# A change to a kernel

A Trainium2 kernel in raw Bass. Each change is traced through the code before it is run; then its result is given, and at the end why.

## The inputs

From the reference program:

~~~python
kernel_name = 'mk_decoder_postln_d4_seqx_r8_6f4fea'
~~~

The reference program's inputs, by name, type and shape:

~~~text
x: float32 [16, 128, 256]
ctx_2048: float32 [16, 128, 256]
mask_BxSxS2_ff0: float32 [16, 128, 128]
L0_attn_Wq: float32 [256, 2048]
L0_attn_Wk: float32 [256, 2048]
L0_attn_Wv: float32 [256, 2048]
L0_attn_Wa: float32 [256, 16]
L0_attn_ba: float32 [16]
L0_attn_Wb: float32 [256, 16]
L0_attn_bb: float32 [16]
L0_attn_Wg: float32 [256, 2048]
L0_attn_Wo: float32 [2048, 256]
L0_attn_qconv_w: float32 [2048, 1, 4]
L0_attn_qconv_b: float32 [2048]
L0_attn_kconv_w: float32 [2048, 1, 4]
L0_attn_kconv_b: float32 [2048]
L0_attn_vconv_w: float32 [2048, 1, 4]
L0_attn_vconv_b: float32 [2048]
L0_attn_ln_g: float32 [128]
L0_attn_ln_b: float32 [128]
L0_xattn_Wq: float32 [256, 256]
L0_xattn_bq: float32 [256]
L0_xattn_Wk: float32 [256, 256]
L0_xattn_bk: float32 [256]
L0_xattn_Wv: float32 [256, 256]
L0_xattn_bv: float32 [256]
L0_ffn_ln_gamma: float32 [256]
L0_ffn_ln_beta: float32 [256]
L0_ffn_spline_bases: float32 [64, 4, 16]
L0_ffn_spline_slopes: float32 [64, 4, 16]
L0_ffn_output_scale: float32 [64]
L1_attn_W_Q: float32 [16, 256, 16]
L1_attn_W_K: float32 [16, 256, 16]
L1_attn_W_V: float32 [16, 256, 16]
L1_attn_W_G: float32 [256, 256]
L1_attn_W_O: float32 [256, 256]
L1_attn_gn_weight: float32 [256]
L1_attn_gn_bias: float32 [256]
L1_xattn_wq: float32 [256, 256]
L1_xattn_bq: float32 [256]
L1_xattn_wkv: float32 [512, 256]
L1_xattn_bkv: float32 [512]
L1_xattn_wp: float32 [256, 256]
L1_xattn_bp: float32 [256]
L1_ffn_wq_gate: int32 [704, 256]
L1_ffn_s_gate: float32 [704]
L1_ffn_wq_up: int32 [704, 256]
L1_ffn_s_up: float32 [704]
L1_ffn_wq_down: int32 [256, 704]
L1_ffn_s_down: float32 [256]
L2_attn_w_q_down: float32 [192, 256]
L2_attn_q_norm_w: float32 [192]
L2_attn_w_q_up: float32 [3072, 192]
L2_attn_w_kv_down: float32 [128, 256]
L2_attn_kv_norm_w: float32 [64]
L2_attn_w_kv_up: float32 [4096, 64]
L2_attn_w_o: float32 [256, 2048]
L2_ffn_W_g: float32 [1024, 256]
L2_ffn_W_u: float32 [1024, 256]
L2_ffn_W_d: float32 [256, 1024]
L3_attn_W_in: float32 [8512, 256]
L3_attn_conv_w: float32 [4352, 1, 4]
L3_attn_conv_b: float32 [4352]
L3_attn_dt_bias: float32 [64]
L3_attn_A_log: float32 [64]
L3_attn_D_param: float32 [64]
L3_attn_norm_w: float32 [4096]
L3_attn_W_out: float32 [256, 4096]
L3_xattn_gamma: float32 []
L3_ffn_W1: float32 [1024, 256]
L3_ffn_B1: float32 [1024]
L3_ffn_W2: float32 [256, 1024]
L3_ffn_B2: float32 [256]
~~~

## The kernel

This version passes the check below. Parts that the changes do not touch are left out, as marked.

~~~python
from contextlib import ExitStack
import numpy as np
import concourse.bass as bass
from concourse import mybir
F32 = mybir.dt.float32
BF16 = mybir.dt.bfloat16
I32 = mybir.dt.int32
ALU = mybir.AluOpType
ACT = mybir.ActivationFunctionType
AX = mybir.AxisListType
NB = 16
T = 128
D = 256
TOK = NB * T
# ... lines 15 to 18 left out
        self.sem, self.base, self.total, self.seen = sem, base, total, 0
    def at(self, n):
        assert 0 < n <= self.total, (n, self.total)
        return self.sem, self.base + n
# ... lines 23 to 28 left out
        self.sem, self.n = sem, 0
# ... lines 30 to 33 left out
def bc(ap, n, inner=False):
    if inner:
        return ap.unsqueeze(2).broadcast_to([ap.shape[0], ap.shape[1], n])
    return ap.unsqueeze(1).broadcast_to([ap.shape[0], n, ap.shape[1]])
def g4(ap):
    return ap.rearrange("p (b t) -> p b t", b=4)
def blk(j, n=128):
    return slice(n * j, n * j + n)
# ... lines 42 to 48 left out
        self.ident = self.at("ident", [128, 128], F32)
        self.identb = self.at("identb", [128, 128], BF16)
        self.negf = self.at("negf", [128, 128], F32)
        self.neg = self.at("neg", [128, 128], BF16)
        self.tril = self.at("trilT", [128, 128], F32)
        self.ones = self.at("ones", [128, 128], F32)
        self.R = self.at("R", [128, 4, D], F32)
        self.st = self.at("st", [128, 4, 12], F32)
        self.rsq = self.at("rsq", [128, 16], F32)
        self.free0 = self.low
        self.ps = ctx.enter_context(nc.psum_tensor("ps", [128, 8, 512], F32))
        sem = lambda name: ctx.enter_context(nc.semaphore(name))
# ... lines 61 to 66 left out
        self.own = {e: sem("own_" + e) for e in ("scalar", "vector", "gpsimd")}
        self.room = {}
    def at(self, name, shape, dt, off=None):
        size = int(np.prod(shape[1:])) * (2 if dt == BF16 else 4)
        size = -(-size // 32) * 32
        if off is None:
            if self.low < self.hole[1] and self.low + size > self.hole[0]:
                self.low = self.hole[1]
            off, self.low = self.low, self.low + size
        self.names += 1
        assert off + size <= 229360, (name, off + size)
        return self.nc.alloc_sbuf_tensor_at(f"{name}_{self.names}", list(shape), dt, offset=off)
# ... lines 79 to 84 left out
        sem, base = spare.pop(0) if spare else (self.ctx.enter_context(self.nc.semaphore(f"{engine}_{name}")), 0)
# ... lines 86 to 89 left out
    def bank(self, n):
        return self.ps[:, n, :]
# ... lines 92 to 137 left out
    def rsqrt(self, dve, own, x, eps, w, scale=None):
# ... lines 139 to 156 left out
        for j, (row, ready) in enumerate(rows):
# ... lines 158 to 165 left out
    def norm_vector(self, dve, own, n, g, sums, R=None):
        R = R or self.R
# ... lines 168 to 202 left out
        for to, of in pairs:
# ... lines 204 to 215 left out
class Delta(Stage):
# ... lines 217 to 223 left out
        self.wv, self.wg, self.wo = c.sets(6, "dwv", 2, 128), c.sets(6, "dwg", 2, 128), c.sets(6, "dwo", D)
        self.id32 = c.f32("did", 32, 32)
        at, self.first, self.batch = 0, [], []
# ... lines 227 to 232 left out
    def load(self, sp):
        c, i = self.c, self.ins
        cols = lambda n, h: i[f"L0_attn_W{n}"].rearrange("(c p) n -> p c n", p=128)[:, :, blk(h)]
# ... lines 236 to 243 left out
        for t in range(-4, self.U + self.LAG):
# ... lines 245 to 261 left out
            if 0 <= n < self.U:
# ... lines 263 to 266 left out
                for k in range(4):
                    to = self.Nd[m % 2, n - self.first[m], :, k, :, :].rearrange("b s t -> s b t")
# ... lines 269 to 287 left out
    def blocks_in(self, sp, v):
# ... lines 289 to 291 left out
        for k in range(4):
            of = self.TTd[m % 2, v - self.first[m], :, k, :, :].rearrange("b c t -> c b t")
            sp.dma_start(g4(self.TT[v % 4][blk(k, 32), :])[:, :, blk(k, 32)], of).then_inc(self.t_sem[v % 4], 16)
        for k in range(3):
            of = self.Td[m % 2, v - self.first[m], :, k, :, :].rearrange("b t c -> t b c")
# ... lines 297 to 299 left out
        self.col = c.f32("dcol", NB, 3, 16)
        self.hl, self.one = c.f32("dhl", 2), c.f32("done", 128)
        self.S3 = c.at("dS3", [96, TOK], BF16)
        self.sel = c.at("dsel", [96, 16], BF16)
# ... lines 304 to 309 left out
        self.KQ, self.E, self.V, self.W = c.sets(2, "dKQ", 4, 2, 128), c.sets(2, "dE", 4, 132), c.sets(2, "dV", 512), c.sets(2, "dW", 512)
        self.G, self.O, self.L, self.GO = c.sets(2, "dG", 512), c.sets(2, "dO", 512), c.f32("dL", 512), c.f32("dGO", 512)
        self.TT, self.T, self.X = c.sets(4, "dTT", 512), c.sets(4, "dT", 4, 64), c.sets(2, "dX", 4, 64)
# ... lines 313 to 315 left out
        self.A, self.B1, self.cum, self.Bt = over("dA", 13, F32), over("dB1", 13, F32, 2048), over("dcum", 12, F32), over("dBt", 12, F32, 2048)
        self.hi, self.mid, self.lo = (over("d" + n, 11, BF16, 1024 * k) for k, n in enumerate(("hi", "mid", "lo")))
        t, s, v, p = ((lambda name, n, e=e: self.sig(e, name, n)) for e in ("tensor", "scalar", "vector", "gpsimd"))
        self.ab_mm, self.ab_tr = t("ab", 1), t("ab_turned", 1)
        self.abs_, self.beta, self.soft = s("abs", 1), s("beta", 1), s("softplus", 1)
        self.cummed, self.cols, self.split, self.ready = v("cum", 1), v("cols", 1), v("split", 4), v("ready", 1)
        self.blank = p("blank", 1)
        self.kp, self.qp, self.vp, self.gp, self.eb = t("k", U), t("q", U), t("v", U), t("gate", U), t("decay", U)
        self.sc, self.vt, self.x32, self.y32, self.x64, self.y64 = t("score", 2 * U), t("v_turned", U), t("x32", U), t("y32", U), t("x64", U), t("y64", U)
# ... lines 325 to 327 left out
        self.wc, self.os, self.gt, self.ex = s("w", U), s("o", U), s("gate", U), s("exp", U)
        self.dk, self.dq, self.dv, self.sk, self.sq, self.sv = v("k", U), v("q", U), v("v", U), v("k_silu", U), v("q_silu", U), v("v_silu", U)
        self.nr, self.on, self.go, self.summed = v("scores", 2 * U), v("o", U), v("gated", U), v("summed", 4)
# ... lines 331 to 340 left out
    def tensor(self, pe):
        c, bank, room = self.c, self.c.bank, self.c.room
# ... lines 343 to 359 left out
        room[2] = room[3] = self.cummed.at(1)
        room[4] = room[5] = self.cols.at(1)
        pe.wait_ge(*self.blank.at(1))
        for step, u, r, g, h in self.order():
# ... lines 364 to 391 left out
            elif step == "x32":
                pe.wait_ge(*room[7])
                pe.wait_ge(self.dma[11 + u % 4], 112 * (u // 4 + 1))
                for b in range(4):
                    for k in range(2):
                        lo, hi = blk(2 * k, 32), blk(2 * k + 1, 32)
# ... lines 398 to 400 left out
            elif step == "y32":
                pe.wait_ge(*self.xc32.at(u + 1))
                TT = g4(self.TT[u % 4][:, :])
                for b in range(4):
                    for k in range(2):
                        lo, hi = blk(2 * k, 32), blk(2 * k + 1, 32)
                        pe.matmul(bank(7)[lo, 128 + 32 * b:160 + 32 * b], self.X[s][hi, b, 0:32], TT[hi, b, hi], start=True, stop=True,
                                  tile_position=(64 * k + 32, 64 * k))
                    lo, hi = blk(0, 32), blk(1, 32)
                    t = pe.matmul(bank(7)[hi, 256 + 32 * b:288 + 32 * b], TT[hi, b, hi], self.X[s][hi, b, 0:32], start=True, stop=True,
                                  tile_position=(32, 32))
                t.then_inc(*self.y32.up)
            elif step == "x64":
                pe.wait_ge(*self.yc32.at(u + 1))
                lo, hi = blk(0, 64), blk(1, 64)
# ... lines 416 to 418 left out
            elif step == "y64":
                pe.wait_ge(*self.xc64.at(u + 1))
                lo, hi, TT = blk(0, 64), blk(1, 64), g4(self.TT[u % 4][:, :])
# ... lines 422 to 468 left out
    def scalar(self, act, own):
        c, bank, small = self.c, self.c.bank, self.small
# ... lines 471 to 480 left out
        for step, u, r, g, h in self.order():
# ... lines 482 to 523 left out
            elif step == "y32":
                act.wait_ge(*self.y32.at(u + 1))
                TT, p = g4(self.TT[u % 4][:, :]), bank(7).rearrange("p (i b n) -> p i b n", i=4, b=4)
                for k in range(2):
                    lo, hi = blk(2 * k, 32), blk(2 * k + 1, 32)
# ... lines 529 to 554 left out
    def vector(self, dve, own):
        c, bank, col, small = self.c, self.c.bank, self.col, self.small
        C1 = 128.0 ** -0.5 / 2
        def then(ins):
            dve.wait_ge(own.sem, own(ins))
# ... lines 560 to 585 left out
        to = lambda n: col[:, :, n, :].rearrange("p (g j) h -> p g j h", j=4)
# ... lines 587 to 592 left out
        def taps(p, acc, k, done):
            acc, p = g4(acc[:, :]), g4(p)
# ... lines 595 to 602 left out
        for step, u, r, g, h in self.order():
# ... lines 604 to 668 left out
    def gpsimd(self, pool, own):
        def then(ins):
            pool.wait_ge(own.sem, own(ins))
# ... lines 672 to 678 left out
        for m, n in enumerate(self.BATCHES):
# ... lines 680 to 685 left out
            for s in range(1, 31):
                part = tmp[:, 0:(31 - s) * s].rearrange("p (t c) -> p t c", c=s)
# ... lines 688 to 706 left out
        self.qk, self.vp, self.sc, self.pt, self.o = t("qk", 16), t("v", 8), t("s", 4), t("pt", 4), t("o", 4)
        self.qkc, self.ex, self.ptc = s("qk", 16), s("exp", 4), s("pt", 4)
# ... lines 709 to 715 left out
        c, bank, room = self.c, self.c.bank, self.c.room
        pe.wait_ge(self.dma[0], 64)
        for step, g, s in self.order():
# ... lines 719 to 759 left out
        c, bank = self.c, self.c.bank
        self.before(act)
        act.wait_ge(self.dma[0], 64)
        for step, g, s in self.order():
# ... lines 764 to 783 left out
        c, bank = self.c, self.c.bank
        self.before(dve)
        dve.wait_ge(self.dma[0], 64)
        for step, g, s in self.order():
# ... lines 788 to 808 left out
class Spline(Stage):
# ... lines 810 to 847 left out
        c, bank, room = self.c, self.c.bank, self.c.room
        self.before(pe)
        for step, g, s in self.order():
# ... lines 851 to 876 left out
        c, bank = self.c, self.c.bank
# ... lines 878 to 880 left out
        for step, g, s in self.order():
# ... lines 882 to 894 left out
    def vector(self, dve, own):
        c, bank, run, BIG = self.c, self.c.bank, self.run, self.BIG
# ... lines 897 to 901 left out
        def then(ins):
            dve.wait_ge(own.sem, own(ins))
        for step, g, s in self.order():
# ... lines 905 to 947 left out
            elif step in ("look", "close"):
# ... lines 949 to 952 left out
                mn, mx, sc = (GT[:, :, n:n + 1].rearrange("p b n -> p (b n)") for n in (129, 130, 128))
# ... lines 954 to 988 left out
        for step, g, s in self.order():
# ... lines 990 to 1008 left out
        self.head, self.rp, self.dm = c.f32("rhead", 8), c.f32("rrp", 2, T), c.f32("rdm", 16, T)
# ... lines 1010 to 1025 left out
        self.pj, self.vg, self.sc, self.o, self.yt = t("qk", 32), t("vg", 16), t("s", 64), t("o", 16), t("y", 16)
        self.gt, self.wo = t("gt", 8), t("wo", 4)
# ... lines 1028 to 1030 left out
        self.qe, self.gp = p("qe", 16), p("norm", 4)
# ... lines 1032 to 1052 left out
        c, bank, room = self.c, self.c.bank, self.c.room
        pe.wait_ge(self.dma[0], 96)
        for step, u, k in self.order():
# ... lines 1056 to 1122 left out
        c, bank = self.c, self.c.bank
        self.before(act)
        for step, u, k in self.order():
# ... lines 1126 to 1147 left out
        c, bank = self.c, self.c.bank
        self.before(dve)
        dve.wait_ge(self.dma[0], 96)
        def then(ins):
            dve.wait_ge(own.sem, own(ins))
        for step, u, k in self.order():
# ... lines 1154 to 1209 left out
        for step, u, k in self.order():
# ... lines 1211 to 1219 left out
class Cross(Stage):
# ... lines 1221 to 1235 left out
        self.wT, self.kb, self.qb, self.row, self.ws = c.f32("xwT", 2, 512), c.f32("xkb", 2, 2), c.f32("xqb", 2, 2), c.f32("xrow", 2), c.f32("xws", 12)
# ... lines 1237 to 1239 left out
        self.E, self.Y, self.MX, self.rc = c.sets(2, "xE", 4, 4, T), c.sets(2, "xY", 3, T), c.sets(2, "xMX", 2, T), c.sets(2, "xrc", 16)
# ... lines 1241 to 1243 left out
        self.sc, self.sh, self.tr, self.o, self.yt, self.otr, self.wo = (
            t("scores", 16), t("largest", 16), t("turned", 32), t("o", 16), t("y", 16), t("ot", 8), t("wo", 4))
        self.wtc, self.ctc, self.kc, self.vk, self.xtc, self.qc = s("w", 2), s("c", 8), s("k", 8), s("v", 8), s("x", 8), s("q", 8)
        self.ex, self.yc, self.otc = s("exp", 32), s("y", 16), s("ot", 8)
# ... lines 1248 to 1250 left out
    def order(self):
# ... lines 1252 to 1254 left out
        for n, part in enumerate(shared(0)):
# ... lines 1256 to 1259 left out
        for t in range(NB + 9):
# ... lines 1261 to 1265 left out
            for step, u, n in (("t", t - 1, 0), ("s", t, 0), ("o", t - 2, 0), ("t", t - 1, 1), ("o", t - 2, 1), ("a", 0, 0), ("sh", t, 0), ("b", 0, 0),
                               ("y", t - 2, 0)):
                if step in ("a", "b"):
                    part = a if step == "a" else b
# ... lines 1270 to 1278 left out
    def scales(self, dve, own, out, x, s):
        n = x.shape[1]
        am, sc, rc = s[:, 0:n], s[:, n:2 * n], s[:, 2 * n:3 * n]
        dve.wait_ge(own.sem, own(dve.tensor_reduce(am, x, AX.X, ALU.max, apply_absolute_value=True)))
# ... lines 1283 to 1294 left out
        c, room = self.c, self.c.room
# ... lines 1296 to 1307 left out
    def tensor(self, pe):
        c, bank, room = self.c, self.c.bank, self.c.room
        self.before(pe)
        pe.wait_ge(self.dma[0], 128)
        for step, u, k in self.order():
# ... lines 1313 to 1383 left out
            elif step == "o":
# ... lines 1385 to 1388 left out
                for i in range(2):
                    for e in range(2):
                        for r in range(4):
                            E = self.E[y][:, r, 2 * i + e, :]
# ... lines 1393 to 1424 left out
        c, bank = self.c, self.c.bank
        self.before(act)
        act.wait_ge(self.dma[0], 128)
        for step, u, k in self.order():
# ... lines 1429 to 1480 left out
        c, bank = self.c, self.c.bank
        self.before(dve)
        dve.wait_ge(self.dma[0], 128)
        for step, u, k in self.order():
# ... lines 1485 to 1547 left out
        for step, u, k in self.order():
# ... lines 1549 to 1669 left out
        def then(ins):
            pool.wait_ge(own.sem, own(ins))
# ... lines 1672 to 1675 left out
class Latent(Stage):
# ... lines 1677 to 1728 left out
    TURNS = ((0, 128), (128, 64), (192, 128))
    def tensor(self, pe):
# ... lines 1731 to 1733 left out
        for step, g, u, e in self.order():
            s, gs, pr = u % 4, g % 2, u % 8
            if step == "a":
                n, i = divmod(g, 2)
                rows = 64 if i else 128
# ... lines 1739 to 1761 left out
            elif step in ("tr0", "tr1", "tr2"):
                i = int(step[2])
                lo, n = self.TURNS[i]
# ... lines 1765 to 1829 left out
    def scalar(self, act, own):
# ... lines 1831 to 1834 left out
        for step, g, u, e in self.order():
            s, gs = u % 4, g % 2
            if step == "a":
                n, i = divmod(g, 2)
                rows = 64 if i else 128
# ... lines 1840 to 1842 left out
            elif step == "b":
                act.wait_ge(*self.bm.at(g + 1))
                act.activation(self.B[:, blk(g, 2), :], bank(2 + g).rearrange("p (q n) -> p q n", q=2), ACT.Copy,
                               scale=self.nw[:, 2:3]).then_inc(*self.bcs.up)
# ... lines 1847 to 1892 left out
    def vector(self, dve, own):
# ... lines 1894 to 1896 left out
        def then(ins):
            dve.wait_ge(own.sem, own(ins))
        for step, g, u, e in self.order():
# ... lines 1900 to 1924 left out
            elif step == "sw":
                dve.wait_ge(*self.up.at(3 * u + 1))
                if u >= 4:
                    dve.wait_ge(*self.acc.at(u - 3))
                dve.tensor_tensor(g4(self.M2[s][:, :]), g4(bank(2)), bc(self.cs[:, 1, :], 4), ALU.mult).then_inc(*self.m2.up)
            elif step == "q":
                rot = blk(e, 64)
                dve.wait_ge(*self.up.at(3 * u + e + 2))
                if u >= 4:
                    dve.wait_ge(*self.sc.at(2 * u - 8 + e + 1))
# ... lines 1935 to 1938 left out
            elif step == "s":
                me = self.m[s][:, e, :]
                dve.wait_ge(*self.sc.at(2 * u + e + 1))
                then(dve.tensor_reduce(me[:, 0:4], g4(bank(4)), AX.X, ALU.max, negate=True))
                dve.tensor_scalar(me[:, 0:4], me[:, 0:4], self.SC, None, ALU.mult).then_inc(*self.mx.up)
                dve.wait_ge(*self.ex.at(2 * u + e + 1))
                if u >= 4:
                    dve.wait_ge(*self.pn.at(2 * u - 8 + e + 1))
                dve.reciprocal(me[:, 8:12], me[:, 4:8]).then_inc(*self.rc.up)
# ... lines 1948 to 1952 left out
            elif step == "close":
                dve.wait_ge(*self.acc.at(u + 1))
# ... lines 1955 to 1957 left out
    def gpsimd(self, pool, own):
        self.before(pool)
        for step, g, u, e in self.order():
            if step == "s":
                pool.wait_ge(*self.rc.at(2 * u + e + 1))
                P = self.P[u % 4][:, e, :, :]
                pool.tensor_tensor(P, P, bc(self.m[u % 4][:, e, 8:12], 128, True), ALU.mult).then_inc(*self.pn.up)
class Channels(Stage):
# ... lines 1966 to 1973 left out
    def load(self, sp):
# ... lines 1975 to 1977 left out
        part = lambda g: (self.ctx[:, blk(g, 4), :], ctx[:, blk(g, 4), :])
# ... lines 1979 to 2007 left out
    def tensor(self, pe):
        c, bank, room = self.c, self.c.bank, self.c.room
        self.before(pe)
        for step, b, k in self.order():
# ... lines 2012 to 2020 left out
            elif step == "s":
# ... lines 2022 to 2030 left out
                t.then_inc(*self.sc.up)
# ... lines 2032 to 2053 left out
            elif step == "o":
                if k == 0:
                    pe.wait_ge(*room[6])
                    pe.wait_ge(*self.ve.at(b + 1))
                    pe.wait_ge(*self.ex.at(4 * b + 4))
# ... lines 2059 to 2071 left out
    def scalar(self, act, own):
        c, bank = self.c, self.c.bank
        self.before(act)
        for step, b, k in self.order():
            y = b % 2
            if step == "vt":
# ... lines 2078 to 2080 left out
                act.copy(self.V[y][:, :, :], bank(7)[:, 0:256].rearrange("p (n c) -> p n c", n=2)).then_inc(*self.vk.up)
            elif step == "t":
# ... lines 2083 to 2088 left out
                a.then_inc(*self.ex.up)
            elif step == "turn":
                c.turn_scalar(act, self.n, b, (7, 7))
    def vector(self, dve, own):
# ... lines 2093 to 2102 left out
        for step, b, k in self.order():
            x, y = b % 3, b % 2
            g, j = divmod(b, 4)
            if step == "s":
                dve.wait_ge(*self.sc.at(2 * b + k + 1))
# ... lines 2108 to 2124 left out
            elif step == "rm":
                dve.wait_ge(own.sem, recip)
                p, R = bank(6)[:, 0:256], self.R[g % 2][:, j, :]
# ... lines 2128 to 2133 left out
                dve.tensor_tensor(R, R, c.X[:, b, :], ALU.add).then_inc(*self.sum.up)
# ... lines 2135 to 2168 left out
class Ternary(Stage):
# ... lines 2170 to 2253 left out
    def scalar(self, act, own):
# ... lines 2255 to 2260 left out
        for step, u, h in self.order():
            g, b = divmod(u, 4)
            if step == "qt":
# ... lines 2264 to 2266 left out
                act.copy(self.QT[u % 2][:, :, :], bank(4).bitcast(BF16).rearrange("p (i t) -> p i t", i=2)).then_inc(*self.qtc.up)
            elif step == "gu":
# ... lines 2269 to 2272 left out
                act.activation(self.G[h][:, :], bank(2 * h), ACT.Silu, scale=self.m[g % 2][:, 8 + b:9 + b]).then_inc(*self.gs.up)
            elif step == "pt" and h == 0:
# ... lines 2275 to 2277 left out
                act.copy(self.PT[u % 2][:, 0:4, :].rearrange("p n t -> p (n t)"), bank(4)).then_inc(*self.pca.up)
            elif step == "turn":
                c.turn_scalar(act, self.n, u, (6, 7))
    def vector(self, dve, own):
        c, bank = self.c, self.c.bank
        def then(ins):
            dve.wait_ge(own.sem, own(ins))
        for step, u, h in self.order():
            g, b = divmod(u, 4)
            if step == "prep":
# ... lines 2288 to 2296 left out
                then(dve.tensor_reduce(m[:, 0:4], XN[:, :, :], AX.X, ALU.max, apply_absolute_value=True))
                if u >= 2:
                    dve.wait_ge(*self.gs.at(8 * u - 8))
                then(dve.reciprocal(m[:, 8:12], m[:, 0:4]))
                then(dve.tensor_scalar(m[:, 4:8], m[:, 8:12], 127.0, None, ALU.mult))
                dve.reciprocal(m[:, 8:12], m[:, 4:8]).then_inc(*self.iv.up)
# ... lines 2303 to 2305 left out
                then(dve.tensor_scalar(XN[:, :, :], XN[:, :, :], MAGIC, 127.0, ALU.subtract, ALU.min))
# ... lines 2307 to 2322 left out
            elif step == "close":
                dve.wait_ge(*self.dw.at(4 * u + 4))
                sums = [own(dve.tensor_tensor(c.R[:, x, :], bank(6 + x // 2)[:, blk(x % 2, 256)], c.X[:, 4 * u + x, :], ALU.add))
                        for x in range(4)]
                c.norm_vector(dve, own, self.n, u, sums)
class Scan(Stage):
    PLACE, REST, EARLY, LOADS = 71296, 0, True, 3
    def weights(self):
        c = self.c
        self.w, self.wo = c.f32("min", 2, 8512), c.f32("mwo", 32, D)
        self.cw, self.s, self.h = c.f32("mcw", 34, 4), c.f32("ms", 98), c.f32("mh", 2)
    def load(self, sp):
# ... lines 2335 to 2337 left out
        self.fetch(sp, 0, (self.w[:, :, 8192:8512], win[:, :, 8192:8512]), (self.cw[:, :, :], i["m_cw"]), (self.s[:, :], i["m_s"]),
                   (self.h[0:64, :], i["m_h"]), (self.h[64:128, :], i["m_h"]))
        self.fetch(sp, 1, (self.w[:, :, 0:4096], win[:, :, 0:4096]), (self.w[:, :, 4096:8192], win[:, :, 4096:8192]))
# ... lines 2341 to 2347 stand in the diff
        self.E = c.sets(4, "mE", 2, 512)
        self.seq = [(0, 32), (0, 33)]
        for g in range(4):
# ... lines 2351 to 2362 stand in the diff
        self.zs, self.cv, self.xs, self.cb, self.m1, self.xd, self.ys = (
            v("z", 128), v("conv", 136), v("silu", 136), v("cb", 4), v("m", 128), v("xd", 128), v("y", 128))
        self.sq0, self.m0, self.sqa = p("sq0", 4), p("m", 128), p("sq", 128)
    def order(self):
        seq, units = self.seq, self.units_before
        for t in range(len(seq) + 6):
            for step, q in (("z", t), ("e0", t - 1), ("x", t), ("e1", t - 1), ("acc", t - 3), ("tr", t - 1), ("x2", t), ("y", t - 2),
                            ("close", t - 3), ("turn", t - 5)):
# ... lines 2371 to 2380 stand in the diff
        c, bank, room = self.c, self.c.bank, self.c.room
        self.before(pe)
        pe.wait_ge(self.dma[0], 80)
        for n in range(2):
            pe.wait_ge(*room[n])
# ... lines 2386 to 2405 stand in the diff
            elif step == "x":
                pe.wait_ge(*room[3])
                self.columns(pe, bank(3), self.w[:, :, 4096 + 128 * i:4224 + 128 * i], g).then_inc(*self.xm.up)
                room[3] = self.cv.at(q + 1)
            elif step == "cb":
                pe.wait_ge(*room[4])
                pe.wait_ge(*self.xs.at(q + 1))
                for j in range(4):
# ... lines 2414 to 2428 stand in the diff
                for j in range(4):
                    t = pe.transpose(bank(6)[:, blk(j)], self.acc[s][:, blk(j)], c.ident[:, :])
                t.then_inc(*self.tr.up)
                room[6] = self.xd.at(u + 1)
            elif step == "y":
# ... lines 2434 to 2437 left out
                for j in range(4):
                    for e in range(2):
                        t = pe.matmul(bank(7)[blk(e, 64), blk(j)], self.tn[s][:, 128 * j + 64 * e:128 * j + 64 * e + 64],
                                      self.E[s][:, e, blk(j)], start=True, stop=True)
                t.then_inc(*self.y.up)
                room[7] = self.ys.at(u + 1)
            elif step == "acc":
                pe.wait_ge(*self.ys.at(u + 1))
                if u == 0:
                    pe.wait_ge(*self.won.at(1))
# ... lines 2448 to 2450 left out
                for j in range(4):
                    t = pe.matmul(bank(j // 2)[:, blk(j % 2, 256)], self.acc[s][:, blk(j)], self.wo[:, i, :],
                                  start=i == 0 and j % 2 == 0, stop=i == 31 and j % 2 == 1, skip_group_check=True)
                t.then_inc(*self.accd.up)
                if i == 31:
                    room[0] = room[1] = self.summed.at(g + 1)
            elif step == "close":
                pe.wait_ge(*room[6])
                pe.wait_ge(*self.sqa.at(u + 1))
                for j in range(4):
                    t = pe.matmul(bank(6)[:, j:j + 1], self.SQ[g % 2][:, blk(j)], c.ones[:, 0:1], start=True, stop=True)
                t.then_inc(*self.sm.up)
                room[6] = self.summed.at(g + 1)
# ... lines 2464 to 2467 left out
    def scalar(self, act, own):
        c, bank = self.c, self.c.bank
        self.before(act)
        act.wait_ge(self.dma[0], 80)
# ... lines 2472 to 2489 stand in the diff
                act.activation(self.Z[s][:, :], bank(2), ACT.Tanh, scale=0.5).then_inc(*self.zt.up)
            elif step == "x":
# ... lines 2492 to 2496 left out
                act.activation(self.acc[s][:, :], bank(3), ACT.Identity, scale=self.cw[:, i, 3:4], bias=self.s[:, i:i + 1]).then_inc(*self.ci.up)
            elif step == "x2":
                act.wait_ge(*self.cv.at(q + 1))
                if self.gone(q):
                    act.wait_ge(*self.sqa.at(self.gone(q)))
                act.activation(self.tn[s][:, :], self.acc[s][:, :], ACT.Tanh, scale=0.5).then_inc(*self.th.up)
# ... lines 2503 to 2508 stand in the diff
                    x = act.activation(self.E[s][:, e, blk(j)], bank(4 + e)[:, blk(j)], ACT.Exp, bias=self.col[:, 4 * g + j, 0, 2 * i + e:2 * i + e + 1])
                x.then_inc(*self.ex.up)
            elif step == "y":
                act.wait_ge(*self.ys.at(u + 1))
                act.activation(self.tn[s][:, :], self.acc[s][:, :], ACT.Square).then_inc(*self.sq.up)
            elif step == "turn":
                c.turn_scalar(act, self.n, g, (6, 7))
    def vector(self, dve, own):
        c, bank = self.c, self.c.bank
        self.before(dve)
# ... lines 2519 to 2570 stand in the diff
                acc, p = g4(self.acc[s][:, :]), g4(bank(3))
                dve.wait_ge(*self.ci.at(q + 1))
                for j in (2, 1, 0):
                    x = dve.scalar_tensor_tensor(out=acc[:, :, 3 - j:T], in0=p[:, :, 0:T - 3 + j], scalar=self.cw[:, i, j:j + 1],
                                                 in1=acc[:, :, 3 - j:T], op0=ALU.mult, op1=ALU.add)
# ... lines 2576 to 2578 left out
            elif step == "x2":
                dve.wait_ge(*self.th.at(q + 1))
                if i == 32 and g:
                    dve.wait_ge(*self.cbm.at(g))
                out = self.acc[s][:, :] if i < 32 else self.BC[:, i - 32, :]
# ... lines 2584 to 2589 stand in the diff
                                         op0=ALU.mult, op1=ALU.mult).then_inc(*self.cb.up)
            elif step == "e1":
                dve.wait_ge(*self.ex.at(2 * u + 2))
                dve.wait_ge(*self.cb.at(g + 1))
# ... lines 2594 to 2599 stand in the diff
                dve.wait_ge(*self.y.at(u + 1))
                then(dve.scalar_tensor_tensor(out=self.acc[s][:, :], in0=self.acc[s][:, :], scalar=self.s[:, 34 + i:35 + i], in1=bank(7),
                                              op0=ALU.mult, op1=ALU.add))
                dve.wait_ge(*self.zs.at(u + 1))
                dve.scalar_tensor_tensor(out=self.acc[s][:, :], in0=self.acc[s][:, :], scalar=0.5, in1=self.Z[s][:, :],
                                         op0=ALU.mult, op1=ALU.mult).then_inc(*self.ys.up)
            elif step == "close":
# ... lines 2607 to 2609 left out
                r = c.rsqrt(dve, own, bank(6)[:, 0:4], 1e-5, [sw[:, blk(n, 4)] for n in range(3)], scale=1.0 / 4096)
                dve.wait_ge(own.sem, r)
                for j in range(4):
                    x = dve.scalar_tensor_tensor(out=c.R[:, j, :], in0=bank(j // 2)[:, blk(j % 2, 256)], scalar=sw[:, j:j + 1],
                                                 in1=c.X[:, 4 * g + j, :], op0=ALU.mult, op1=ALU.add)
                x.then_inc(*self.summed.up)
                dve.wait_ge(*self.summed.at(g + 1))
                c.norm_vector(dve, own, self.n, g, [0] * 4)
# ... lines 2618 to 2633 stand in the diff
        w.then_inc(*self.won.up)
# ... lines 2635 to 2640 stand in the diff
            elif step == "e0":
                pool.wait_ge(*self.ex.at(2 * u + 1))
                pool.wait_ge(*self.cb.at(g + 1))
                pool.tensor_tensor(g4(self.E[s][:, 0, :]), g4(self.E[s][:, 0, :]), self.CB[g % 2][:, :, :], ALU.mult).then_inc(*self.m0.up)
            elif step == "y":
# ... lines 2646 to 2650 left out
                pool.tensor_tensor(self.SQ[g % 2][:, :], self.SQ[g % 2][:, :], self.tn[s][:, :], ALU.add).then_inc(*self.sqa.up)
class Quant(Stage):
# ... lines 2653 to 2694 left out
    def tensor(self, pe):
        c, bank, room = self.c, self.c.bank, self.c.room
        self.before(pe)
        for step, u, h in self.order():
            g, b = divmod(u, 4)
            if step == "wt":
                pe.wait_ge(*self.wm.at(3 * u + 1))
                pe.wait_ge(*room[7])
                pe.transpose(bank(7)[0:1, 0:128], self.g1[:, u:u + 1], c.ident[:, :]).then_inc(*self.wt.up)
            elif step == "wb":
                pe.wait_ge(*self.wm.at(3 * u + 2))
                pe.matmul(bank(7)[:, 128:129], c.ones[0:1, :], self.g1[0:1, 2 + u:3 + u], start=True, stop=True).then_inc(*self.wt.up)
# ... lines 2707 to 2744 left out
    def scalar(self, act, own):
        c, bank = self.c, self.c.bank
        self.before(act)
        for step, u, h in self.order():
            if step == "qt":
# ... lines 2750 to 2752 left out
                act.copy(self.QT[u % 2][:, :, :], bank(4).bitcast(BF16).rearrange("p (i t) -> p i t", i=2)).then_inc(*self.qtc.up)
# ... lines 2754 to 2756 left out
            elif step == "hq":
# ... lines 2758 to 2760 left out
                act.copy(self.HT[u % 2][:, :, :], bank(5).bitcast(BF16).rearrange("p (n t) -> p n t", n=8)).then_inc(*self.htc.up)
    def vector(self, dve, own):
# ... lines 2763 to 2765 left out
        def then(ins):
            dve.wait_ge(own.sem, own(ins))
# ... lines 2768 to 2773 left out
        for step, u, h in self.order():
            g, b = divmod(u, 4)
            if step == "wt":
                dve.tensor_reduce(g1[:, u:u + 1], flat2[u], AX.X, ALU.max, apply_absolute_value=True).then_inc(*self.wm.up)
                dve.wait_ge(*self.wt.at(2 * u + 1))
                dve.tensor_reduce(g1[0:1, 2 + u:3 + u], bank(7)[0:1, 0:128], AX.X, ALU.max).then_inc(*self.wm.up)
# ... lines 2780 to 2867 left out
def _constants():
# ... lines 2869 to 2879 left out
    scale = xs[None, :] ** (pos[:, None] / np.float32(64))
# ... lines 2881 to 2907 left out
def _layout(a):
# ... lines 2909 to 2911 left out
    cols = lambda v: v.reshape(-1, 128).T
    rows = lambda v: np.broadcast_to(v[None, :], (128, v.shape[0]))
# ... lines 2914 to 2985 left out
~~~

## The check

Each version is built for the chip and then run in the instruction-level simulator with its race detector on. The run must end, and the outputs must be finite and agree with the reference within bounds. A version can fail by a data race, a semaphore race, a deadlock, NaN or inf, wrong values, a read of memory that it has not written, or a refusal by the build. The simulator fills memory that was never written with NaN and refuses most reads of bytes that still belong to an earlier tile. The race detector takes semaphore waits and drains, with what follows from them, as order. Queue order serves between TensorE's matmuls and transposes, except in the row-tile case below; on another engine it does not order a compute instruction's write after an earlier compute instruction's read, whatever the distance. It also counts as data races, when nothing orders them, two engines on one PSUM bank and 32-partition quadrant, reads included; two matmuls from different row tiles of one tiling mode into one bank and quadrant; and two Pool instructions in which different Q7 cores both read or both write the same 16 partitions, the cores being counted from each operand's start partition. A wait on an engine's compute instruction covers its earlier compute instructions. Most reads of SBUF or PSUM bytes last written under another tensor's name are refused, padding included.

## Change 1, to the kernel above

~~~diff
--- before.py
+++ after.py
@@ -2341,7 +2341,9 @@
         self.fetch(sp, 2, (self.wo[:, :, :], i["m_wo"].rearrange("(i p) n -> p i n", p=128)))
     def buffers(self):
         c = self.c
-        self.S3, self.sel = c.at("mS3", [96, 2, TOK], BF16), c.at("msel", [96, 32], BF16)
+        self.S3, self.sel = c.at("mS3", [128, 2, TOK], BF16), c.at("msel", [128, 8], BF16)
+        self.neg4 = c.at("mneg4", [128, 4, T], BF16)
+        self.spread = c.R[:, :, :].rearrange("p j d -> p (j d)").bitcast(BF16)[:, 0:1536].rearrange("p (g f k r) -> p g f k r", g=2, f=2, k=3)
         self.col, self.ah = c.f32("mcol", NB, 2, 64), c.f32("mah", 2)
         self.BC, self.CB, self.SQ, self.sw = c.f32("mBC", 2, 512), c.sets(2, "mCB", 4, T), c.sets(2, "mSQ", 512), c.f32("msw", 16)
         self.acc, self.tn, self.Z = c.sets(4, "macc", 512), c.sets(4, "mtn", 512), c.sets(4, "mZ", 512)
@@ -2351,12 +2353,16 @@
             self.seq += [(g, i) for i in range(32)]
             if g < 3:
                 self.seq[-4:-4] = [(g + 1, 32), (g + 1, 33)]
+        flat = lambda tile: tile[:, :, :].rearrange("p b t -> p (b t)")
+        self.chain = ((self.Z[0][:, :], self.E[0][:, 0, :], self.E[0][:, 1, :], self.E[3][:, 0, :], self.E[3][:, 1, :]),
+                      (self.SQ[1][:, :], flat(self.CB[1]), self.Z[1][:, :], self.E[1][:, 0, :], self.E[1][:, 1, :]))
         self.units_before = [sum(i < 32 for _, i in self.seq[:q]) for q in range(len(self.seq))]
         t, s, v, p = ((lambda name, n, e=e: self.sig(e, name, n)) for e in ("tensor", "scalar", "vector", "gpsimd"))
-        self.dm, self.dtr = t("dt", 2), t("dt_turned", 2)
-        self.abs_, self.e0, self.ln = s("dt_abs", 2), s("dt_exp", 2), s("dt_ln", 2)
-        self.sc, self.cols, self.parts, self.split = v("dt_scan", 2), v("dt_cols", 2), v("dt_parts", 2), v("dt_split", 2)
-        self.aexp, self.won, self.split2, self.summed = s("a", 1), p("wo", 1), p("dt_split", 2), v("summed", 4)
+        self.dm, self.dtr, self.dsp = t("dt", 2), t("dt_turned", 2), t("dt_spread", 8)
+        self.abs_, self.e0, self.ln, self.rel = s("dt_abs", 2), s("dt_exp", 2), s("dt_ln", 2), s("dt_relu", 2)
+        self.sc, self.parts, self.seld = v("dt_scan", 2), v("dt_parts", 2), v("sel", 1)
+        self.cols, self.split = s("dt_cols", 2), s("dt_split", 8)
+        self.aexp, self.tables, self.won, self.summed = s("a", 1), p("tables", 2), p("wo", 1), v("summed", 4)
         self.zm, self.xm, self.cbm, self.eb, self.tr, self.y, self.accd, self.sm = (
             t("z", 128), t("x", 136), t("cb", 4), t("e", 256), t("turn", 128), t("y", 128), t("acc", 128), t("sum", 4))
         self.zt, self.ci, self.th, self.ex, self.sq = s("z", 128), s("conv0", 136), s("tanh", 136), s("exp", 256), s("sq", 128)
@@ -2371,10 +2377,16 @@
                 if not 0 <= q < len(seq):
                     continue
                 g, i = seq[q]
+                if step == "x2" and t < 3:
+                    yield "chain", t, 0, 0, 0
                 if i < 32 and (step not in ("close", "turn") or i == 31) or step in ("x", "x2"):
                     yield step, q, units[q], g, i
                 elif i == 33 and step == "e0":
                     yield "cb", q, units[q], g, i
+                if step == "x" and t == 0:
+                    yield "parts", 0, 0, 0, 0
+                elif step == "x2" and t == 2:
+                    yield "parts", 1, 0, 0, 0
     def gone(self, q):
         return self.units_before[q - 3] if q >= 4 else 0
     def tensor(self, pe):
@@ -2386,20 +2398,31 @@
             for e in range(2):
                 t = self.columns(pe, bank(n)[blk(e, 64), :], self.w[:, :, 8448:8512], 2 * n + e)
             t.then_inc(*self.dm.up)
-            room[n] = self.parts.at(n + 1)
-        for n in range(2):
-            for b in (4 + 2 * n, 5 + 2 * n):
-                pe.wait_ge(*room[b])
-            pe.wait_ge(*self.sc.at(n + 1))
-            for j in range(4):
-                pe.transpose(bank(4 + 2 * n)[:, blk(j)], self.Z[n][:, blk(j)], c.ident[:, :])
-                t = pe.transpose(bank(5 + 2 * n)[:, blk(j)], self.acc[n][:, blk(j)], c.ident[:, :])
-            t.then_inc(*self.dtr.up)
-            room[4 + 2 * n] = room[5 + 2 * n] = self.cols.at(n + 1)
+            room[n] = self.rel.at(n + 1)
         pe.wait_ge(self.dma[1], 32)
         for step, q, u, g, i in self.order():
             s = q % 4
-            if step == "z":
+            if step == "parts":
+                x, e, cum, d, r = self.chain[q]
+                to = 6 if q else 4
+                for b in (to, to + 1):
+                    pe.wait_ge(*room[b])
+                pe.wait_ge(*self.sc.at(q + 1))
+                for j in range(4):
+                    pe.transpose(bank(to)[:, blk(j)], cum[:, blk(j)], c.ident[:, :])
+                    t = pe.transpose(bank(to + 1)[:, blk(j)], x[:, blk(j)], c.ident[:, :])
+                t.then_inc(*self.dtr.up)
+                room[to] = room[to + 1] = self.cols.at(q + 1)
+                pe.wait_ge(*self.parts.at(q + 1))
+                pe.wait_ge(*self.tables.at(1))
+                for gp in range(2):
+                    for f in range(2):
+                        pe.wait_ge(*room[6 + f])
+                        for k, part in enumerate((r.bitcast(BF16)[:, 0:512], r.bitcast(BF16)[:, 512:1024], e.bitcast(BF16)[:, 0:512])):
+                            t = pe.matmul(bank(6 + f), self.spread[:, gp, f, k, :], part, start=k == 0, stop=k == 2)
+                        t.then_inc(*self.dsp.up)
+                        room[6 + f] = self.split.at(4 * q + 2 * gp + f + 1)
+            elif step == "z":
                 pe.wait_ge(*room[2])
                 self.columns(pe, bank(2), self.w[:, :, blk(i)], g).then_inc(*self.zm.up)
                 room[2] = self.zs.at(u + 1)
@@ -2414,15 +2437,24 @@
                     t = pe.matmul(bank(4)[:, blk(j)], self.BC[:, 0, blk(j)], self.BC[:, 1, blk(j)], start=True, stop=True)
                 t.then_inc(*self.cbm.up)
                 room[4] = self.cb.at(g + 1)
-            elif step in ("e0", "e1"):
-                e = int(step[1])
-                h, gs, p = 2 * i + e, blk(g, 512), bank(4 + e)
-                if i == 0 and e == 0:
-                    pe.wait_ge(*(self.split if g < 2 else self.split2).at(g % 2 + 1))
-                pe.wait_ge(*room[4 + e])
-                pe.matmul(p, self.sel[:, h % 32:h % 32 + 1].broadcast_to([96, 128]), self.S3[:, h // 32, gs], start=True, stop=False)
-                pe.matmul(g4(p), c.identb[:, :], bc(c.neg[:, :], 4), start=False, stop=True).then_inc(*self.eb.up)
-                room[4 + e] = self.ex.at(2 * u + e + 1)
+            elif step == "e0":
+                a, f, m = i // 16, i // 8 % 2, i % 8
+                if i == 0:
+                    pe.wait_ge(*self.split.at(2 * g + 2))
+                if u == 0:
+                    pe.wait_ge(*self.seld.at(1))
+                    pe.wait_ge(*self.tables.at(2))
+                for e in range(2):
+                    pe.wait_ge(*room[4 + e])
+                    row = blk(2 * a + e, 32)
+                    pe.matmul(bank(4 + e), self.sel[row, m:m + 1].broadcast_to([32, 128]), self.S3[row, f, blk(g, 512)], start=True, stop=False)
+                for e in range(2):
+                    row = blk(2 * a + e, 32)
+                    for k in range(4):
+                        t = pe.matmul(g4(bank(4 + e)[blk(k, 32), :]), c.identb[row, row], bc(self.neg4[row, k, :], 4), start=False, stop=True,
+                                      tile_position=(row.start, 32 * k))
+                    t.then_inc(*self.eb.up)
+                    room[4 + e] = self.ex.at(2 * u + e + 1)
             elif step == "tr":
                 pe.wait_ge(*room[6])
                 pe.wait_ge(*self.xs.at(q + 1))
@@ -2472,18 +2504,29 @@
         act.activation(self.ah[:, 0:1], self.h[:, 1:2], ACT.Exp).then_inc(*self.aexp.up)
         for n in range(2):
             act.wait_ge(*self.dm.at(n + 1))
-            act.activation(self.tn[n][:, :], bank(n), ACT.Abs, bias=self.h[:, 0:1]).then_inc(*self.abs_.up)
+            act.activation(self.chain[n][1], bank(n), ACT.Abs, bias=self.h[:, 0:1]).then_inc(*self.abs_.up)
         for n in range(2):
+            e = self.chain[n][1]
             act.wait_ge(*self.abs_.at(n + 1))
-            act.activation(self.tn[n][:, :], self.tn[n][:, :], ACT.Exp, scale=-1.0).then_inc(*self.e0.up)
+            act.activation(e, e, ACT.Exp, scale=-1.0).then_inc(*self.e0.up)
         for n in range(2):
+            x, e, u, d, r = self.chain[n]
             act.wait_ge(*self.e0.at(n + 1))
-            act.activation(self.Z[n][:, :], self.tn[n][:, :], ACT.Ln, bias=1.0).then_inc(*self.ln.up)
-        act.wait_ge(*self.split.at(2))
-        act.wait_ge(*self.cols.at(2))
+            act.activation(u, e, ACT.Ln, bias=1.0).then_inc(*self.ln.up)
+            act.activation(x, bank(n), ACT.Relu, bias=self.h[:, 0:1]).then_inc(*self.rel.up)
         for step, q, u, g, i in self.order():
             s = q % 4
-            if step == "z":
+            if step == "parts":
+                act.wait_ge(*self.dtr.at(q + 1))
+                for k, by in ((0, -1.0), (1, 0.5)):
+                    to = self.col[:, blk(q, 8), k, :].rearrange("p (e j) h -> p j e h", e=2)
+                    x = act.activation(to, bank((6 if q else 4) + k).rearrange("p (j e h) -> p j e h", j=4, e=2), ACT.Copy, scale=by)
+                x.then_inc(*self.cols.up)
+                for n in range(4):
+                    gp, f = divmod(n, 2)
+                    act.wait_ge(*self.dsp.at(4 * q + n + 1))
+                    act.copy(self.S3[:, f, blk(2 * q + gp, 512)], bank(6 + f)).then_inc(*self.split.up)
+            elif step == "z":
                 act.wait_ge(*self.zm.at(u + 1))
                 if self.gone(q):
                     act.wait_ge(*self.ys.at(self.gone(q)))
@@ -2503,6 +2546,8 @@
             elif step in ("e0", "e1"):
                 e = int(step[1])
                 act.wait_ge(*self.eb.at(2 * u + e + 1))
+                if i == 0 and e == 0:
+                    act.wait_ge(*self.cols.at(g // 2 + 1))
                 if self.gone(q):
                     act.wait_ge(*self.y.at(self.gone(q)))
                 for j in range(4):
@@ -2519,52 +2564,45 @@
         dve.wait_ge(self.dma[0], 80)
         def then(ins):
             dve.wait_ge(own.sem, own(ins))
-        for k in range(3):
-            dve.tensor_copy(self.sel[blk(k, 32), :], c.identb[blk(k, 32), blk(k, 32)])
+        def chain(n, k):
+            x, e, u, d, r = self.chain[n]
+            if k == 0:
+                dve.wait_ge(*self.e0.at(n + 1))
+                then(dve.tensor_scalar(d, e, 1.0, 1.0, ALU.add, ALU.subtract))
+                dve.wait_ge(*self.ln.at(n + 1))
+                o = own(dve.scalar_tensor_tensor(out=u, in0=d, scalar=0.0, in1=u, op0=ALU.is_equal, op1=ALU.max))
+                dve.wait_ge(own.sem, o)
+                then(dve.scalar_tensor_tensor(out=d, in0=d, scalar=0.0, in1=d, op0=ALU.is_equal, op1=ALU.add))
+                then(dve.reciprocal(d, d))
+            elif k == 1:
+                then(dve.tensor_tensor(d, d, e, ALU.mult))
+                then(dve.tensor_tensor(d, d, u, ALU.mult))
+                dve.wait_ge(*self.rel.at(n + 1))
+                then(dve.tensor_tensor(x, x, d, ALU.add))
+                then(dve.tensor_scalar(e, x, self.ah[:, 1:2], None, ALU.mult))
+                for j in range(4):
+                    y = dve.tensor_tensor_scan(u[:, blk(j)], c.ones[:, :], e[:, blk(j)], 0.0, ALU.mult, ALU.add)
+                y.then_inc(*self.sc.up)
+            else:
+                hi, mid, lo = r.bitcast(BF16)[:, 0:512], r.bitcast(BF16)[:, 512:1024], e.bitcast(BF16)[:, 0:512]
+                dve.wait_ge(*self.sc.at(n + 1))
+                then(dve.tensor_copy(hi, u))
+                then(dve.tensor_tensor(d, u, hi, ALU.subtract))
+                then(dve.tensor_copy(mid, d))
+                then(dve.tensor_tensor(d, d, mid, ALU.subtract))
+                dve.tensor_copy(lo, d).then_inc(*self.parts.up)
+        rows = c.ident[:, :].rearrange("p (r k m) -> p m r k", r=4, k=4)
+        dve.tensor_reduce(self.sel[:, :], rows[:, :, :, 0:3], AX.XY, ALU.add).then_inc(*self.seld.up)
         dve.tensor_scalar(self.s[:, 34:66], self.s[:, 34:66], 0.5, None, ALU.mult)
         dve.wait_ge(*self.aexp.at(1))
-        dve.tensor_scalar(self.ah[:, 1:2], self.ah[:, 0:1], -1.0, None, ALU.mult)
-        for n in range(2):
-            x, e, u, d, q = self.acc[n][:, :], self.tn[n][:, :], self.Z[n][:, :], self.E[n][:, 0, :], self.E[n][:, 1, :]
-            dve.wait_ge(*self.dm.at(n + 1))
-            dve.wait_ge(*self.abs_.at(n + 1))
-            dve.tensor_scalar(x, bank(n), self.h[:, 0:1], 0.0, ALU.add, ALU.max)
-            dve.wait_ge(*self.e0.at(n + 1))
-            then(dve.tensor_scalar(d, e, 1.0, 1.0, ALU.add, ALU.subtract))
-            dve.scalar_tensor_tensor(out=q, in0=d, scalar=0.0, in1=e, op0=ALU.is_equal, op1=ALU.mult)
-            then(dve.scalar_tensor_tensor(out=d, in0=d, scalar=0.0, in1=d, op0=ALU.is_equal, op1=ALU.add))
-            then(dve.reciprocal(d, d))
-            then(dve.tensor_tensor(d, d, e, ALU.mult))
-            dve.wait_ge(*self.ln.at(n + 1))
-            then(dve.tensor_tensor(d, d, u, ALU.mult))
-            then(dve.tensor_tensor(d, d, q, ALU.add))
-            then(dve.tensor_tensor(x, x, d, ALU.add))
-            then(dve.tensor_scalar(e, x, self.ah[:, 1:2], None, ALU.mult))
-            for j in range(4):
-                y = dve.tensor_tensor_scan(u[:, blk(j)], c.ones[:, :], e[:, blk(j)], 0.0, ALU.mult, ALU.add)
-            y.then_inc(*self.sc.up)
-            dve.wait_ge(*self.sc.at(n + 1))
-            hi, mid, lo = (q.bitcast(BF16)[:, 0:512], q.bitcast(BF16)[:, 512:1024], e.bitcast(BF16)[:, 0:512])
-            then(dve.tensor_copy(hi, u))
-            then(dve.tensor_tensor(d, u, hi, ALU.subtract))
-            then(dve.tensor_copy(mid, d))
-            then(dve.tensor_tensor(d, d, mid, ALU.subtract))
-            dve.tensor_copy(lo, d).then_inc(*self.parts.up)
-            dve.wait_ge(*self.parts.at(n + 1))
-            for g in ((0, 1) if n == 0 else ()):
-                for k, of in enumerate((hi, mid, lo)):
-                    for f in range(2):
-                        y = dve.tensor_copy(self.S3[blk(k, 32), f, blk(g, 512)], of[64 * g + 32 * f:64 * g + 32 * f + 32, :])
-                y.then_inc(*self.split.up)
-            dve.wait_ge(*self.dtr.at(n + 1))
-            for k, f in ((0, -1.0), (1, 0.5)):
-                to = self.col[:, blk(n, 8), k, :].rearrange("p (e j) h -> p j e h", e=2)
-                y = dve.tensor_scalar(to, bank(4 + 2 * n + k).rearrange("p (j e h) -> p j e h", j=4, e=2), f, None, ALU.mult)
-            y.then_inc(*self.cols.up)
-        dve.wait_ge(*self.split2.at(2))
+        then(dve.tensor_scalar(self.ah[:, 1:2], self.ah[:, 0:1], -1.0, None, ALU.mult))
+        for k in range(3):
+            chain(0, k)
         for step, q, u, g, i in self.order():
             s = q % 4
-            if step == "z":
+            if step == "chain":
+                chain(1, q)
+            elif step == "z":
                 dve.wait_ge(*self.zt.at(u + 1))
                 dve.scalar_tensor_tensor(out=self.Z[s][:, :], in0=self.Z[s][:, :], scalar=1.0, in1=bank(2), op0=ALU.add, op1=ALU.mult).then_inc(*self.zs.up)
             elif step == "x":
@@ -2584,6 +2622,8 @@
                 dve.scalar_tensor_tensor(out=out, in0=self.tn[s][:, :], scalar=1.0, in1=self.acc[s][:, :], op0=ALU.add, op1=ALU.mult).then_inc(*self.xs.up)
             elif step == "cb":
                 dve.wait_ge(*self.cbm.at(g + 1))
+                if g == 1:
+                    dve.wait_ge(*self.dsp.at(8))
                 if g >= 2:
                     dve.wait_ge(*self.m0.at(32 * g - 32))
                 dve.scalar_tensor_tensor(out=self.CB[g % 2][:, :, :], in0=g4(bank(4)), scalar=0.25, in1=bc(c.tril[:, :], 4),
@@ -2594,6 +2634,8 @@
                 dve.tensor_tensor(g4(self.E[s][:, 1, :]), g4(self.E[s][:, 1, :]), self.CB[g % 2][:, :, :], ALU.mult).then_inc(*self.m1.up)
             elif step == "tr":
                 dve.wait_ge(*self.tr.at(u + 1))
+                if i == 0:
+                    dve.wait_ge(*self.cols.at(g // 2 + 1))
                 dve.tensor_tensor(self.tn[s][:, :].rearrange("p (b h q) -> p b h q", b=4, h=2), bank(6).rearrange("p (b h q) -> p b h q", b=4, h=2),
                                   self.col[:, blk(g, 4), 1, 2 * i:2 * i + 2].unsqueeze(3).broadcast_to([128, 4, 2, 64]), ALU.mult).then_inc(*self.xd.up)
             elif step == "y":
@@ -2618,16 +2660,20 @@
     def gpsimd(self, pool, own):
         c = self.c
         self.before(pool)
+        zero = own(pool.memset(self.spread[:, :, :, :, :], 0.0))
+        pool.wait_ge(own.sem, zero)
+        for g in range(2):
+            for f in range(2):
+                heads = c.identb[:, blk(g, 64)].rearrange("p (a f m e) -> p f a e m", a=2, f=2, e=2)[:, f]
+                for k in range(3):
+                    to = self.spread[:, g, f, k, :].rearrange("p (a e k m) -> p k a e m", a=2, e=2, k=4)[:, k]
+                    x = pool.tensor_copy(to, heads)
+        x.then_inc(*self.tables.up)
+        for r in range(4):
+            for k in range(4):
+                x = pool.tensor_copy(self.neg4[blk(r, 32), k, :], c.neg[blk(k, 32), :])
+        x.then_inc(*self.tables.up)
         pool.wait_ge(self.dma[0], 80)
-        pool.wait_ge(*self.parts.at(2))
-        q, e = self.E[1][:, 1, :], self.tn[1][:, :]
-        parts = (q.bitcast(BF16)[:, 0:512], q.bitcast(BF16)[:, 512:1024], e.bitcast(BF16)[:, 0:512])
-        for g in (2, 3):
-            for k, of in enumerate(parts):
-                for f in range(2):
-                    pool.wait_ge(own.sem, own(pool.tensor_copy(self.S3[blk(k, 32), f, blk(g, 512)],
-                                                               of[64 * (g - 2) + 32 * f:64 * (g - 2) + 32 * f + 32, :])))
-            pool.nop().then_inc(*self.split2.up)
         pool.wait_ge(self.dma[2], 16)
         for i in range(32):
             w = pool.tensor_scalar(self.wo[:, i, :], self.wo[:, i, :], self.s[:, 66 + i:67 + i], 1.0, ALU.mult, ALU.mult)
@@ -2635,6 +2681,8 @@
         for step, q, u, g, i in self.order():
             s = q % 4
             if step == "cb":
+                if g == 1:
+                    pool.wait_ge(*self.dtr.at(2))
                 if g >= 2:
                     pool.wait_ge(*self.sm.at(g - 1))
                 pool.memset(self.SQ[g % 2][:, :], 0.0).then_inc(*self.sq0.up)
~~~

### Trace

1. Hunks in order.
   - Buffers: `S3` becomes [128,2,TOK], `sel` [128,8]; new `neg4` [128,4,T] bf16 (1024 B per partition); `spread` is a bf16 view of `c.R`.
   - `chain` names scratch: Z0, E0, E3 for half 0; SQ1, CB1, Z1, E1 for half 1. Signals are recast: `dsp` 8, `rel` 2, `seld` 1, `split` 8 on ACT, `cols` on ACT, `tables` 2 on Pool.
   - `order` yields "chain" and "parts".
   - PE: spread matmuls into banks 6 and 7; 32-row sel and mask matmuls into banks 4 and 5.
   - ACT: Relu, col copies, S3 copies, a `cols` wait.
   - DVE: chain split into k=0..2, `sel` by reduce, waits on `dsp` and `cols`.
   - Pool: memset and 12 copies into `spread`, 16 copies into `neg4`; the old S3 copies and their own-waits go; `dtr` wait before the SQ1 memset.

2. Space and views. `neg4` adds 1024 B and `sel` shrinks by 32 B; the base and hole are left out, so no total is formed. `spread` takes 2·2·3·128 = 1536 of `c.R`'s 2048 bf16. Both widths fit their views.

3. Order, first trips. seq starts (0,32),(0,33),(0,0),(0,1).
   - t=0 gives x0, parts 0, chain 0, x2.
   - t=1 gives x1, chain 1, x2.
   - t=2 gives z2, cb, x2nd unit, chain 2, x2, parts 1.
   - t=3 gives e0 of q=2.

   Does parts 0 deadlock? It needs `sc` 1 and `parts` 1, and DVE runs all of chain(0,·) before its loop. Parts 1 needs `sc` 2 (DVE, t=1) and `parts` 2 (DVE, t=2, ahead of that x2). DVE's x waits only `ci`, which ACT issues before its own parts 1. No cycle in the printed lines.

4. Counts. `dsp` rises 4 per half, and ACT waits 4q+n+1. `split` rises in the same order. `room[6+f] = self.split.at(4*q+2*gp+f+1)` names the copy of that bank. PE e0 waits `split.at(2*g+2)`: g=0 needs 2, g=3 needs 8, the last. `eb` still rises twice per unit, now both in e0, and ACT's e1 waits 2u+2. Counts close.

5. Index maths. Spread row 32(2a+e)+8k+m takes head 32a+16f+2m+e. Unit i uses a=i//16, f=i//8%2, m=i%8, so the head is 2i+e. Columns `blk(g,64)` of identb select partitions 64·gp+h, matching `bank(n)[blk(e,64), :]`. `sel[p,m]` is 1 for p%8==m with k below 3, so hi, mid and lo add up. Rows with k=3 are zero from the memset. Values agree.

6. Softplus. With d==0, u becomes max(1,u)=1 and d becomes 1, so the product is e, as the old q term gave. Otherwise u=max(0,u) is unchanged. The wait on `o` stands between the read of d and its overwrite. `ah[:,1:2]` is written under `then` before chain(0,1). Closes.

7. Scratch reuse.
   - Z0 is next written by ACT for q=4 and E3 for q=3, both after ACT waited `dtr` 1 and `dsp` 4.
   - E0 and E1 come later still, E1 after `dsp` 8.
   - SQ1's memset waits `dtr` 2; CB1's write waits `dsp` 8.
   - `c.R` is written by DVE in close of g=0, after cb of g=1, since (1,33) stands four places before (0,31) in seq. `dsp` 8 therefore covers it.
   - Whether `before(pool)` covers the previous stage's use of `c.R` is left out.

8. PE rows. For one e, the sel matmul and the four mask matmuls all use row tile 2a+e and bank 4+e. The two values of e use different banks, so no two row tiles meet in a bank. Units are separated by `ex`. Start covers all four quadrants and one stop falls in each; how the group check takes that is not visible. Row 96 for the sel matmul has no explicit `tile_position`; the Trainium skill (TensorE) allows starts at 0/32/64/96.

9. DVE `sel`: `tensor_reduce(..., AX.XY, ALU.add)` from fp32 ident to bf16. Values are 0 or 1, so they are exact. Whether the builder demands a low-precision allowance here, and whether one is in force, is in left-out lines. This stays an open risk of refusal.

10. Pool, new head. The memset is followed by `pool.wait_ge(own.sem, zero)`. Then come twelve `pool.tensor_copy(to, heads)` over 128 partitions: start 0, core c on partitions 16c to 16c+15 for both operands. Among themselves, equal cores meet equal partitions and the bytes are disjoint. Clean.

11. Pool, next block. `x.then_inc(*self.tables.up)` is an increment, not a wait. Right after it: `pool.tensor_copy(self.neg4[blk(r, 32), k, :], c.neg[blk(k, 32), :])`. For r=0, k=1 the input starts at partition 32. Counted from the operand's start, core 0 reads partitions 32-47 and core 1 reads 48-63. In the last spread copy, core 2 read partitions 32-47 of identb. Is there an order between them? No `own` wait, drain or other wait stands between. The check counts two Pool instructions in which different cores both read the same 16 partitions as a race, whatever the bytes. The Trainium skill's GPSIMD page says each core starts instruction N+1 as soon as its own share of N ends, so queue order does not help.

12. The write side agrees. For r=1, core 0 writes partitions 32-47 of `neg4`, while core 2 wrote partitions 32-47 of `spread`, again with no wait since the copies. The r=0, k=1 read meets it first.

13. The exit of the block: the sixteen copies are followed by waits on `dma[0]` and `dma[2]`, then the 128-partition `wo` `tensor_scalar`, where core 2 takes 32-47. Those waits are on loads, and nothing printed makes them follow the copies. The removed block had `pool.wait_ge(own.sem, own(...))` round every offset copy, which ordered each one before what followed; the new block has none.

14. Correction to a possible reading of step 11: if the detector asked for shared bytes, identb against neg and spread against `neg4` would be disjoint. But a rule that counts two reads cannot rest on a byte conflict, so it applies to partitions as stated.

15. Weighing. Deadlock, counts, values and scratch reuse close. The missing wait between the full-width spread copies and the 32-partition `neg4` copies on Pool is unordered on every schedule. The bf16 add-reduce could be refused at build and the partial-quadrant stops by the group check, but no printed line shows that. The forecast is a data race on Pool between different Q7 cores.

Verdict before the run: it fails with a data race (chance of passing: 17 in 100).

### Result

The version was refused by the build.

~~~text
ValueError: Not accumulating in float32! This might be a precision bug. Fix or silence `with nc.allow_low_precision(reason=...):`
  line 3031, in kernel: program(nc, ins, out)
  line 2901, in program: @block.vector
  line 2906, in _: stage.vector(dve, own)
  line 2595, in vector: dve.tensor_reduce(self.sel[:, :], rows[:, :, :, 0:3], AX.XY, ALU.add).then_inc(*self.seld.up)
~~~

## Trying a fix

Step 9 found the refusal: line 2595 adds `ident` entries into bf16 `self.sel`, hence "Not accumulating in float32!". An fp32 destination and a cast are needed. Steps 11 to 13 name a hidden second fault, Pool's unordered core mappings, mended by waits on `tables` 1 and 2.

~~~diff
--- before.py
+++ after.py
@@ -2593,5 +2593,6 @@
                 dve.tensor_copy(lo, d).then_inc(*self.parts.up)
         rows = c.ident[:, :].rearrange("p (r k m) -> p m r k", r=4, k=4)
-        dve.tensor_reduce(self.sel[:, :], rows[:, :, :, 0:3], AX.XY, ALU.add).then_inc(*self.seld.up)
+        then(dve.tensor_reduce(self.sw[:, 0:8], rows[:, :, :, 0:3], AX.XY, ALU.add))
+        dve.tensor_copy(self.sel[:, :], self.sw[:, 0:8]).then_inc(*self.seld.up)
         dve.tensor_scalar(self.s[:, 34:66], self.s[:, 34:66], 0.5, None, ALU.mult)
         dve.wait_ge(*self.aexp.at(1))
@@ -2670,8 +2671,10 @@
                     x = pool.tensor_copy(to, heads)
         x.then_inc(*self.tables.up)
+        pool.wait_ge(*self.tables.at(1))
         for r in range(4):
             for k in range(4):
                 x = pool.tensor_copy(self.neg4[blk(r, 32), k, :], c.neg[blk(k, 32), :])
         x.then_inc(*self.tables.up)
+        pool.wait_ge(*self.tables.at(2))
         pool.wait_ge(self.dma[0], 80)
         pool.wait_ge(self.dma[2], 16)
~~~

The sum now lands in fp32 `sw`, unused until `close`, and the copy casts exact zeros and ones after an own wait. No buffer is added and `seld` still rises once. Both Pool waits follow their own increments, so they cannot deadlock; the sixteen `neg4` copies agree on cores among themselves. Left risks are how the group check takes the partial-quadrant stops and the left-out start of the stage, where `spread` overwrites `c.R`. Chance of passing: 72 in 100.

The patched version passed the check.

The run confirms that the fp32 sum, the cast and the two Pool waits pass together; the patched version was not run on a chip. The patch cures the refusal. The `tables` waits were never run without the cast, nor left out, so the second fault is not proven. They give up overlap on Pool before and after the `neg4` copies. That `sw` is free until `close` rests partly on left-out lines. The try called an fp32 destination and a cast needed, which is too strong: the message also offers `nc.allow_low_precision` around the instruction, and that was not tried.

## Why change 1 failed

The refusal goes by dtype: by the build's message, an adding reduction must accumulate in float32 unless `nc.allow_low_precision` surrounds it. The values are harmless, since each output sums twelve entries of `c.ident`, of which at most one is 1. Before the change, `sel` was filled by `tensor_copy`, which accumulates nothing.

The check's rule for Pool counts two instructions in which different cores both read or both write the same 16 partitions. The removed offset copies each had an own-wait. That this would have been reported next is likely, but no run showed it.

On a chip. The build refuses this version, so no program exists and nothing reaches a chip.

The trace in hindsight. Step 9 quoted the instruction, saw the bf16 output and named the refusal as "an open risk of refusal". The fault lies in the weighing of step 15, which set that risk aside because "no printed line shows that" and forecast a data race. The printed code gave an adding reduce, a BF16 `sel` and no `allow_low_precision` at the call, and the check counts a refusal by the build as a failure. Exact 0/1 values do not answer a dtype check. A build refusal also precedes any race, so this risk had to be weighed first, even though the builder's rule itself stood in no printed line.

Steps 10 to 13 name a likely second fault by the stated rule, and the patched version orders both places. They put it rightly at the boundaries: the `neg4` copies agree among themselves on their cores and differ against the full-width `spread` copies before and the full-width `wo` instructions after. No run reached the race detector without those waits.

To carry over. When a change adds an adding `tensor_reduce`, check the dtype of its output operand: bf16 outside `nc.allow_low_precision` is refused even where every sum is exact, and that comes before any race.
